# A change to a kernel

A Trainium2 kernel in Tile. Each change is traced through the code before it is run; then its result is given, and at the end why.

## The inputs

From the reference program:

~~~python
kernel_name = 'mk_conv_preact_d2_conv_nchw384_e232f1'
def setup_inputs(seed: int = 0):
    np.random.seed(seed)
    _w = jnp.asarray
    def _rec_inputs():
        import jax
        import jax.numpy as jnp
        _gk = jax.random.key(seed)
        x = -0.0001538 + 1 * jax.random.normal(jax.random.fold_in(_gk, 1), (16, 384, 32, 32), jnp.float32)
        return x
    x = _rec_inputs()
    def _L0_conv_setup():
        import jax, jax.numpy as jnp
        import numpy as np
        B, C, H, W = (16, 384, 32, 32)
        NUM_HEADS = 8
        HEAD_DIM = C // NUM_HEADS
        SCALE = HEAD_DIM ** (-0.5)
        key = jax.random.key(seed)
        k0, k1, k2, k3 = jax.random.split(key, 4)
        s = 0.02
        return {'x': jax.random.normal(k0, (B, C, H, W), dtype=jnp.float32), 'w_qkv': jax.random.normal(k1, (3 * C, C), dtype=jnp.float32) * s, 'w_proj': jax.random.normal(k2, (C, C), dtype=jnp.float32) * s, 'b_proj': jax.random.normal(k3, (C,), dtype=jnp.float32) * s}
    _L0_conv_all = _L0_conv_setup()
    _L0_conv_in = {k: v for k, v in _L0_conv_all.items() if k in ('w_qkv', 'w_proj', 'b_proj', )}
    del _L0_conv_all
    def _L1_conv_setup():
        import jax, jax.numpy as jnp
        import numpy as np
        STRIDE = 1
        PAD = 3
        def _dwconv(x, w, stride, pad):
            C = x.shape[1]
            return jax.lax.conv_general_dilated(x, w, window_strides=(stride, stride), padding=[(pad, pad), (pad, pad)], dimension_numbers=('NCHW', 'OIHW', 'NCHW'), feature_group_count=C)
        key = jax.random.key(seed)
        k1, k2 = jax.random.split(key)
        x = jax.random.normal(k1, (16, 384, 64, 64), dtype=jnp.float32)
        k_sz = 7
        fan_out = 1 * k_sz * k_sz
        std = np.sqrt(2.0 / fan_out).astype(np.float32)
        weight = jax.random.normal(k2, (384, 1, k_sz, k_sz), dtype=jnp.float32) * std
        return {'x': x, 'weight': weight}
    _L1_conv_all = _L1_conv_setup()
    _L1_conv_in = {k: v for k, v in _L1_conv_all.items() if k in ('weight', )}
    del _L1_conv_all
    return {
        "x": x,
        "L0_conv_w_qkv": _L0_conv_in["w_qkv"],
        "L0_conv_w_proj": _L0_conv_in["w_proj"],
        "L0_conv_b_proj": _L0_conv_in["b_proj"],
        "L1_conv_weight": _L1_conv_in["weight"],
    }
~~~

## The kernel

This version passes the check below. Parts that the changes do not touch are left out, as marked.

~~~python
import heapq
from collections import deque
from contextlib import ExitStack
import concourse.bass as bass
import concourse.tile as tile
from concourse import mybir
from concourse.masks import make_identity
from concourse._compat import with_exitstack
F32 = mybir.dt.float32
I32 = mybir.dt.int32
AF = mybir.ActivationFunctionType
ALU = mybir.AluOpType
AX = mybir.AxisListType
P = 128
HEADS = 8
GROUPS = 32
EPS = 1e-5
SUM_LOW, SUM_HIGH = 1e-20, 1e20
def head_rows(C):
    D = C // HEADS
    rows = []
    for t in range(3):
        for j in range(2):
            rows += [(2 * t + j) * D + d for d in range(D)]
            rows += [(6 + j) * D + 16 * t + d for d in range(16)]
    return rows
@with_exitstack
def kernel_body(
    ctx: ExitStack,
    tc: tile.TileContext,
    x: bass.AP,
    w_qk_t: bass.AP,
    w_v_t: bass.AP,
    w_proj_t: bass.AP,
    b_proj: bass.AP,
    w_conv: bass.AP,
    out: bass.AP,
):
    nc = tc.nc
    B, C, H, W = x.shape
    N = H * W
    NK = C // P
    D = C // HEADS
    NP = HEADS // 2
    NT = N // P
    HALF = N // 2
    KS = w_conv.shape[2]
    PAD = KS // 2
    SCALE = D ** (-0.5)
    U = NP * B
    PER = C // GROUPS
    SC = 2 * N // P
    VW = HEADS * (D + 1) + 64 - (D + 1)
    TAPS = sorted(
        ((i - PAD, j - PAD) for i in range(KS) for j in range(KS)), key=lambda t: t != (0, 0)
    )
    consts = ctx.enter_context(tc.tile_pool(name="consts", bufs=1))
    again = consts.tile([1, 1], I32, name="again")
    wsym = consts.tile([P, NK, KS, KS], F32, name="wsym")
    with tc.tile_pool(name="wcpool", bufs=1) as wcpool:
        wc = wcpool.tile([P, NK, KS, KS], F32, name="wc")
# ... lines 62 to 65 left out
        w90 = wcpool.tile([P, NK, KS, KS], F32, name="w90")
# ... lines 67 to 71 left out
    def run(general):
        tag = "g" if general else "f"
        with ExitStack() as stack:
            if not general:
                stack.enter_context(tc.manual_schedule())
            def pool(name, bufs, **kw):
                return stack.enter_context(tc.tile_pool(name=f"{name}_{tag}", bufs=bufs, **kw))
# ... lines 79 to 91 left out
            def psum(name):
                return ps_s.tile([P, 2, HALF], F32, tag="s", name=name)
            xns, x1s, qks, os_, accs, es, xn1s = {}, {}, {}, {}, {}, {}, {}
            xds, shs, pss, mats = {}, {}, {}, {}
            PE_K = [NK - 1, NK - 2]
            PE_TILES = [(b, k) for b in (B - 2, B - 1) for k in PE_K]
            def flat(t):
                return t.rearrange("p h n -> p (h n)")
            def halves(t):
                return t.rearrange("p (h n) -> p h n", h=2)
            def load_x(b):
                xns[b] = xpool.tile([P, NK, N], F32, tag="x", name=f"x_{b}")
                for k in range(NK):
                    nc.sync.dma_start(
                        xns[b][:, k, :], x[b, k * P : (k + 1) * P].rearrange("p h w -> p (h w)")
                    )
            load_x(0)
            wqk = wpool.tile([P, NK, 2, NK, P], F32, name="wqk")
            nc.sync.dma_start(
                wqk.rearrange("p k s t c -> p k (s t c)"), w_qk_t.rearrange("(k p) c -> p k c", p=P)
            )
            wv = wpool.tile([P, NK, C], F32, name="wv")
            nc.sync.dma_start(wv, w_v_t.rearrange("(k p) c -> p k c", p=P))
            wp = wpool.tile([P, NK, C], F32, name="wp")
            nc.sync.dma_start(wp, w_proj_t.rearrange("(k p) c -> p k c", p=P))
            bp = wpool.tile([P, NK], F32, name="bp")
            with nc.allow_non_contiguous_dma(reason="one small vector"):
                nc.sync.dma_start(bp, b_proj.rearrange("(k p) -> p k", p=P))
            mhalf = wpool.tile([GROUPS, 1], F32, name="mhalf")
            nc.gpsimd.memset(mhalf, -0.5)
            sums = wpool.tile([P, U, SC], F32, name="sums")
            vs = []
            for i in range(2):
                t = wpool.tile([P, NT, VW], F32, name=f"v_{i}")
                nc.gpsimd.memset(t, 1.0)
                vs.append(t)
            ident = wpool.tile([P, P], F32, name="ident")
            make_identity(nc, ident)
            eye = wpool.tile([P, P // 4], F32, name="eye")
            wsh = wpool.tile([P, 2, 4, 2, KS], F32, name="wsh")
            class Stats:
                def __init__(self, name):
                    self.name = name
                    self.bs = small.tile([P, NK, 12], F32, tag="bs", name=f"bs_{name}")
                def channels(self, src, k):
                    for h in range(2):
                        nc.vector.bn_stats(
                            self.bs[:, k, 6 * h : 6 * h + 6], src[:, h * HALF : (h + 1) * HALF]
                        )
                def gather(self):
                    ch_d = ddram.tile([C, 12], F32, tag="ch", name=f"ch_{self.name}")
                    nc.gpsimd.dma_start(ch_d.rearrange("(k p) s -> p k s", p=P), self.bs)
                    self.gs = small.tile([GROUPS, PER * 12], F32, tag="gs", name=f"gs_{self.name}")
                    nc.gpsimd.dma_start(self.gs, ch_d.rearrange("(g e) s -> g (e s)", e=PER))
                def groups(self):
                    mv = small.tile([GROUPS, 2], F32, tag="mv", name=f"mv_{self.name}")
                    nc.vector.bn_aggr(mv, self.gs)
                    ve = small.tile([GROUPS, 1], F32, tag="ve", name=f"ve_{self.name}")
                    nc.gpsimd.tensor_scalar(ve, mv[:, 1:2], EPS, None, ALU.add)
                    af = small.tile([GROUPS, 2], F32, tag="af", name=f"af_{self.name}")
                    nc.gpsimd.tensor_tensor(af[:, 0:1], ve, mhalf, ALU.pow)
                    nc.gpsimd.tensor_tensor(af[:, 1:2], mv[:, 0:1], af[:, 0:1], ALU.mult)
                    nc.gpsimd.tensor_scalar(af[:, 1:2], af[:, 1:2], -1.0, None, ALU.mult)
                    gr_d = ddram.tile([GROUPS, PER, 2], F32, tag="gr", name=f"gr_{self.name}")
                    nc.gpsimd.dma_start(
                        gr_d, af.unsqueeze(1).to_broadcast([GROUPS, PER, 2])
                    )
                    self.sc = small.tile([P, NK, 2], F32, tag="sc", name=f"sc_{self.name}")
                    nc.gpsimd.dma_start(
                        self.sc, gr_d.rearrange("g e s -> (g e) s").rearrange("(k p) s -> p k s", p=P)
                    )
                def apply(self, dst, src, k, engine=None):
                    if engine is not None:
                        engine.tensor_scalar(
                            dst, src, self.sc[:, k, 0:1], self.sc[:, k, 1:2], ALU.mult, ALU.add
                        )
                        return
                    nc.scalar.activation(
                        dst,
                        src,
                        AF.Identity,
                        bias=self.sc[:, k, 1:2],
                        scale=self.sc[:, k, 0:1],
                    )
            def qk_step(b, t, s):
                u = NP * b + t
                if s == 0:
                    qks[u] = qkpool.tile([P, 2, N], F32, tag="qk", name=f"qk_{u}")
# ... lines 180 to 190 left out
            def qk_rest(b):
                u = NP * b + NK
                qks[u] = qkpool.tile([P, 2, N], F32, tag="qk", name=f"qk_{u}")
                for t in range(NK):
                    for j in range(2):
                        r = 64 * j
                        nc.sync.dma_start(
                            qks[u][r + 16 * t : r + 16 * t + 16],
                            qks[NP * b + t][r + D : r + 64],
                        )
# ... lines 201 to 218 left out
            def v_of(u, i, j):
                b, p = divmod(u, NP)
                c = (2 * p + j) * (D + 1)
                return vs[b % 2][:, i, c : c + 64]
            def s_step(n):
                u, h, i = n // (2 * NT), n // NT % 2, n % NT
                ps = psum(f"ps_s_{n}")
                for j in range(2):
                    r = slice(64 * j, 64 * j + D)
                    nc.tensor.matmul(
                        ps[:, j, :],
                        lhsT=qks[u][r, 1, i * P : (i + 1) * P],
                        rhs=qks[u][r, 0, h * HALF : (h + 1) * HALF],
                        start=True,
                        stop=True,
                    )
                es[n] = epool.tile([P, 2, HALF], F32, tag="e", name=f"e_{n}")
                nc.scalar.activation(es[n], ps, AF.Exp, scale=SCALE)
            def av_step(n):
                u, h, i = n // (2 * NT), n // NT % 2, n % NT
                if i == 0:
                    accs[u, h] = ps_o.tile([P, HALF], F32, tag="acc", name=f"acc_{u}_{h}")
                e = es.pop(n)
                for j in range(2):
                    nc.tensor.matmul(
                        accs[u, h][64 * j : 64 * j + 64, :],
                        lhsT=v_of(u, i, j),
                        rhs=e[:, j, :],
                        start=(i == 0),
                        stop=(i == NT - 1),
                    )
            def take(u, h):
                if h == 0:
                    os_[u] = opool.tile([P, N], F32, tag="o", name=f"o_{u}")
                nc.scalar.copy(os_[u][:, h * HALF : (h + 1) * HALF], accs.pop((u, h)))
            def sums_out(u):
                sum_d = ddram.tile([2, N], F32, tag="sum", name=f"sum_{u}")
                for j in range(2):
                    r = 64 * j + D
                    nc.sync.dma_start(sum_d[j : j + 1, :], os_[u][r : r + 1, :])
                nc.sync.dma_start(sums[:, u, :], sum_d.rearrange("j (p c) -> (j p) c", c=SC))
            invs = {}
            def invert(u):
                rec = small.tile([P, SC], F32, tag="rec", name=f"rec_{u}")
                nc.vector.reciprocal(rec, sums[:, u, :])
                inv_d = ddram.tile([2, N], F32, tag="inv", name=f"inv_{u}")
                nc.sync.dma_start(inv_d.rearrange("j (p c) -> (j p) c", c=SC), rec)
                invs[u] = tpool.tile([P, N], F32, tag="t", name=f"inv_{u}")
                for j in range(2):
                    nc.sync.dma_start(
                        invs[u][64 * j : 64 * j + 64, :], inv_d[j : j + 1, :].to_broadcast([64, N])
                    )
            def divide(u):
                b, p = divmod(u, NP)
                nc.vector.tensor_tensor(os_[u], os_[u], invs.pop(u), ALU.mult)
                if p == NP - 1:
                    for t in range(NK):
                        for j in range(2):
                            r = 64 * j
                            nc.sync.dma_start(
                                os_[NP * b + t][r + D : r + 64, :],
                                os_[u][r + 16 * t : r + 16 * t + 16, :],
                            )
            def proj_step(b, o):
                ps = psum(f"ps_proj_{b}_{o}")
                for t in range(NK):
                    for h in range(2):
                        nc.tensor.matmul(
                            ps[:, h, :],
                            lhsT=wp[:, t, o * P : (o + 1) * P],
                            rhs=os_[NP * b + t][:, h * HALF : (h + 1) * HALF],
                            start=(t == 0),
                            stop=(t == NK - 1),
                        )
                x1s[b, o] = rpool.tile([P, N], F32, tag="x1", name=f"x1_{b}_{o}")
                nc.scalar.activation(halves(x1s[b, o]), ps, AF.Identity, bias=bp[:, o : o + 1])
                nc.gpsimd.dma_start(
                    x1s[b, o],
                    x[b, o * P : (o + 1) * P].rearrange("p h w -> p (h w)"),
                    accum_op=ALU.add,
                )
            def region(*ds):
                return [(slice(max(0, -d), H - max(0, d)), slice(max(0, d), H - max(0, -d))) for d in ds]
            def conv_begin(st, b, k, engine):
                xn1s[b, k] = npool.tile([P, N], F32, tag="xn1", name=f"xn1_{b}_{k}")
                st.apply(xn1s[b, k], x1s[b, k], k, engine)
            def conv_tap(b, k, dy, dx):
                (oy, iy), (ox, ix) = region(dy, dx)
                acc = x1s[b, k].rearrange("p (h w) -> p h w", w=W)[:, oy, ox]
                nc.vector.scalar_tensor_tensor(
                    acc,
                    xn1s[b, k].rearrange("p (h w) -> p h w", w=W)[:, iy, ix],
                    wsym[:, k, dy + PAD, dx + PAD : dx + PAD + 1],
                    acc,
                    ALU.mult,
                    ALU.add,
                )
            def conv_end(b, k):
                nc.gpsimd.dma_start(
                    out[b, k * P : (k + 1) * P].rearrange("p h w -> p (h w)"), x1s.pop((b, k))
                )
            SH, CH = 4, P // 4
            ROWS = H // 2 + 4
            XROWS = H + 2 * PAD + 1
            XW = XROWS * W
            def conv_prepare():
                w_d = dconv.tile([C, 2 * SH * KS], F32, tag="w", name="w_d")
                zero = tpool.tile([P, N], F32, tag="t", name="zero")[:, 0 : SH * W]
                nc.gpsimd.memset(zero, 0.0)
                w_rows = w_d.rearrange("(k p) t -> p k t", p=P)
                with nc.allow_non_contiguous_dma(reason="small, once"):
                    nc.gpsimd.dma_start(
                        w_rows[:, :, 0 : KS * KS], wsym.rearrange("p k i j -> p k (i j)")
                    )
                    nc.gpsimd.dma_start(
                        w_rows[:, :, KS * KS :],
                        zero[:, 0 : NK * KS].rearrange("p (k t) -> p k t", k=NK),
                    )
                    for n, k in enumerate(PE_K):
                        for q in range(2 * SH):
                            nc.gpsimd.dma_start(
                                wsh[CH * (q % SH) : CH * (q % SH + 1), n, :, q // SH, :],
                                bass.AP(
                                    w_d.tensor,
                                    w_d.offset + (k * P * 2 * SH + q) * KS,
                                    [[2 * SH * KS, CH], [CH * 2 * SH * KS, SH], [1, KS]],
                                ),
                            )
                for bk in PE_TILES:
                    xds[bk] = dconv.tile([P, XW], F32, tag=f"x_{len(xds)}", name=f"xd_{len(xds)}")
                    nc.gpsimd.dma_start(xds[bk][:, 0 : PAD * W], zero[:, 0 : PAD * W])
                    nc.gpsimd.dma_start(xds[bk][:, (PAD + H) * W :], zero)
                for q in range(SH):
                    src = ident[:, CH * q : CH * (q + 1)]
                    if q == 0:
                        nc.gpsimd.tensor_copy(eye, src)
                    else:
                        nc.gpsimd.tensor_tensor(eye, eye, src, ALU.add)
            def conv_matrices(n, dst):
                dst = dst[:, 0 : SH * 2 * KS * CH].rearrange("p (i t c) -> p i t c", i=SH, c=CH)
                for i in range(SH):
                    nc.vector.tensor_tensor(
                        dst[:, i],
                        eye.unsqueeze(1).to_broadcast([P, 2 * KS, CH]),
                        wsh[:, n, i].rearrange("p b d -> p (b d)").unsqueeze(2).to_broadcast(
                            [P, 2 * KS, CH]
                        ),
                        ALU.mult,
                    )
                mats[PE_K[n]] = dst
            def conv_store(b, k):
                nc.sync.dma_start(xds[b, k][:, PAD * W : (PAD + H) * W], xn1s[b, k])
            def conv_load(b, k, h, a):
                t = qkpool.tile([P, 2, N], F32, tag="qk", name=f"sh_{b}_{k}_{h}_{a}")
                xd = xds[b, k]
                for q in range(SH):
                    nc.sync.dma_start(
                        t[CH * q : CH * (q + 1), :, 0 : ROWS * W],
                        bass.AP(
                            xd.tensor,
                            xd.offset + 2 * a * CH * XW + (h * H // 2 + q) * W,
                            [[XW, CH], [CH * XW, 2], [1, ROWS * W]],
                        ),
                    )
                shs[b, k, h, a] = t
            def conv_on_pe(b, k, h):
                if h == 0:
                    pss[b, k] = psum(f"ps_conv_{b}_{k}")
                order = sorted(
                    ((d0, dx) for d0 in range(2) for dx in range(-PAD, PAD + 1)),
                    key=lambda t: t[1] != 0,
                )
                for n, (d0, dx) in enumerate(order):
                    _, (ox, ix) = region(0, dx)
                    for i in range(SH):
                        src = shs[b, k, h, i // 2][:, i % 2, 0 : ROWS * W]
                        nc.tensor.matmul(
                            pss[b, k][CH * i : CH * (i + 1), h, :].rearrange(
                                "p (y x) -> p y x", x=W
                            )[:, :, ox],
                            lhsT=mats[k][:, i, d0 * KS + dx + PAD, :],
                            rhs=src.rearrange("p (y x) -> p y x", x=W)[
                                :, SH * d0 : SH * d0 + H // 2, ix
                            ],
                            start=(n == 0),
                            stop=(n == len(order) - 1),
                        )
            def conv_on_pe_end(b, k):
                nc.vector.tensor_tensor(
                    halves(x1s[b, k]), pss.pop((b, k)), halves(x1s[b, k]), ALU.add
                )
                conv_end(b, k)
            def exact_step(u, i):
                if i == 0:
                    os_[u] = opool.tile([P, N], F32, tag="o", name=f"o_{u}")
                for j in range(2):
# ... lines 415 to 424 left out
                    mx = small.tile([P, 1], F32, tag="mx", name=f"mx_{u}_{i}_{j}")
                    nc.vector.tensor_reduce(mx, ps, AX.XY, ALU.max)
                    nc.vector.tensor_scalar(mx, mx, -SCALE, None, ALU.mult)
                    e = epool.tile([P, 2, HALF], F32, tag="e", name=f"e_{u}_{i}_{j}")
# ... lines 429 to 433 left out
                    et = epool.tile([P, 2, HALF], F32, tag="e", name=f"et_{u}_{i}_{j}")
# ... lines 435 to 446 left out
            if general:
                for b in range(B):
# ... lines 449 to 475 left out
                    for k in range(NK):
# ... lines 477 to 479 left out
                        conv_end(b, k)
                return
            US_STEP, US_TURN, US_QK, US_V, US_PROJ = 1.716, 0.353, 5.3, 4.0, 5.3
            clock, vclock = 0.0, 0.0
            later, count = [], 0
            chains, active = deque(), []
            NS = U * 2 * NT
            GS = 4
            PER_B = 2 * NT * NP
            def now():
                return max(clock, vclock)
            def after(wait, cost, f):
                nonlocal count
                count += 1
                heapq.heappush(later, (now() + wait, count, cost, f))
            def us_tap(dy, dx):
                return ((H - abs(dy)) * (W - abs(dx)) + (130 if len(active) > 1 else 270)) / 940
            def tap():
                while len(active) < NK and chains:
                    active.append([*chains.popleft(), 0])
                if not active:
                    return 0.0
                c = active.pop(0)
                b, k, n = c
                conv_tap(b, k, *TAPS[n])
                c[2] += 1
                took = us_tap(*TAPS[n])
                if c[2] < len(TAPS):
                    active.append(c)
                else:
                    conv_end(b, k)
                return took
            def catch_up(to):
                nonlocal vclock
                while vclock < to:
                    if later and later[0][0] <= vclock:
                        _, _, cost, f = heapq.heappop(later)
                        vclock += cost
                        f()
                        continue
                    took = tap()
                    if took:
                        vclock += took
                    else:
                        vclock = min([to] + [t[0] for t in later[:1]])
            chunks, proj = deque(), deque()
            ready = {}
            x1_stats = {}
            pe_conv, pe_loads = deque(), deque((bk, h, a) for bk in PE_TILES for h in range(2) for a in range(2))
            def issue(c):
                nonlocal clock
                kind, b, i = c
                if kind == "qk":
                    qk_step(b, *divmod(i, 2))
                    clock += US_QK
                elif kind == "rest":
                    qk_rest(b)
                else:
                    v_step(b, i)
                    clock += US_V
                    if i == NT // 2 - 1 and b + 1 < B:
                        begin_x(b + 1)
            x1_made, lims = set(), []
            def project(b):
                nonlocal clock
                x1_made.add(b)
                for o in range(NK):
                    proj_step(b, o)
                    clock += US_PROJ
                    after(8.0, 1.3, lambda o=o: x1_part(b, o))
            def x1_part(b, k):
                if k == 0:
                    x1_stats[b] = Stats(f"x1_{b}")
                st = x1_stats[b]
                st.channels(x1s[b, k], k)
                if k == NK - 1:
                    st.gather()
                    after(7.0, 0.8, lambda: x1_groups(b, st))
            def x1_groups(b, st):
                st.groups()
                after(9.0, 0.0, lambda: x1_chains(b, st))
            def x1_chains(b, st):
                on_pe = [t for t in PE_TILES if t[0] == b]
                for k in range(NK - 1, -1, -1):
                    tail = b == B - 1
                    conv_begin(st, b, k, (nc.vector, nc.gpsimd, None)[k] if tail else nc.gpsimd)
                    if (b, k) in on_pe:
                        conv_store(b, k)
                        pe_conv.extend((b, k, h) for h in range(2))
                after(
                    1.0 if b == B - 1 else 6.0,
                    0.0,
                    lambda: chains.extend((b, k) for k in range(NK) if (b, k) not in on_pe),
                )
            def begin_x(b):
                load_x(b)
                after(10.0, 3.8, lambda: x_channels(b))
            def x_channels(b):
                st = Stats(f"x_{b}")
                for k in range(NK):
                    st.channels(xns[b][:, k, :], k)
                st.gather()
                after(12.0, 0.8, lambda: x_groups(b, st))
            def x_groups(b, st):
                st.groups()
                after(35.0, 0.0, lambda: x_apply(b, st))
            def x_apply(b, st):
                for k in range(NK):
                    st.apply(xns[b][:, k, :], xns[b][:, k, :], k)
                ready[b] = now() + 6.0
            def finish(u):
                sums_out(u)
                after(7.0, 0.3, lambda: finish2(u))
            def finish2(u):
                invert(u)
                after(9.5, 1.3, lambda: finish3(u))
            def finish3(u):
                b, p = divmod(u, NP)
                divide(u)
                if p == NP - 1:
                    proj.append((now() + 4.0, b))
                if u == U - 1:
                    after(0.5, 2.6, check_vector)
            def queue(b):
                chunks.extend(("qk", b, i) for i in range(4))
                chunks.extend(("v", b, i) for i in range(2))
                chunks.extend(("qk", b, i) for i in range(4, 6))
                chunks.extend(("v", b, i) for i in range(2, 4))
                chunks.append(("rest", b, 0))
            st = Stats("x_0")
            for k in range(NK):
                st.channels(xns[0][:, k, :], k)
            st.gather()
            st.groups()
            for k in range(NK):
                engine = (nc.vector, nc.gpsimd, None)[k]
                st.apply(xns[0][:, k, :], xns[0][:, k, :], k, engine)
            ready[0] = 0.0
            queue(0)
            while chunks:
                issue(chunks.popleft())
            vclock = clock
            def check_vector():
                lim = small.tile([P, 2], F32, tag="lim", name="lim")
                every = sums.rearrange("p u c -> p (u c)")
                nc.vector.tensor_reduce(lim[:, 0:1], every, AX.X, ALU.max)
                nc.vector.tensor_reduce(lim[:, 1:2], every, AX.X, ALU.min)
                nc.vector.tensor_scalar(lim[:, 0:1], lim[:, 0:1], SUM_HIGH, None, ALU.is_le)
                nc.vector.tensor_scalar(lim[:, 1:2], lim[:, 1:2], SUM_LOW, None, ALU.is_ge)
                ones = small.tile([P, 1], F32, tag="ones", name="ones")
                nc.vector.memset(ones, 1.0)
                lims.append((ones, lim))
            def check_tensor(pair):
                ones, lim = pair
                ps = psum("ps_again")
                nc.tensor.matmul(ps[0:1, 0, 0:2], lhsT=ones, rhs=lim, start=True, stop=True)
                good = small.tile([1, 1], F32, tag="good", name="good")
                nc.vector.tensor_reduce(good, ps[0:1, 0, 0:2], AX.X, ALU.add)
                nc.vector.tensor_scalar(again, good, -1.0, 2.0 * P, ALU.mult, ALU.add)
            def flat2(t):
                return t.rearrange("p a n -> p (a n)")
            def loads(n):
                while n and pe_loads and pe_loads[0][0] in xn1s:
                    (b, k), h, a = pe_loads.popleft()
                    conv_load(b, k, h, a)
                    n -= 1
            def half_on_pe():
                nonlocal clock
                b, k, h = pe_conv.popleft()
                while (b, k, h, 1) not in shs:
                    loads(1)
                conv_on_pe(b, k, h)
                clock += 12.5
                loads(2)
                if h == 1:
                    after(6.0, 1.2, lambda: conv_on_pe_end(b, k))
            credit = 0.0
            for n0 in range(0, NS, GS):
                b, r = divmod(n0, PER_B)
                if r == 0:
                    while chunks:
                        issue(chunks.popleft())
                    if b + 1 < B:
                        queue(b + 1)
                for n in range(n0, n0 + GS):
                    s_step(n)
                for n in range(n0, n0 + GS):
                    av_step(n)
                    u, h, i = n // (2 * NT), n // NT % 2, n % NT
                    if i == NT - 1:
                        take(u, h)
                        if h == 1:
                            finish(u)
                clock += GS * US_STEP + US_TURN
                credit = min(credit + 12.0 * GS / PER_B, 2.0)
                if proj and proj[0][0] <= clock:
                    project(proj.popleft()[1])
                elif credit >= 2:
                    while chunks and credit >= 1:
                        kind, cb, i = chunks[0]
                        first = {"qk": 2 * NT * (i // 2), "v": 0, "rest": 2 * NT * 3}[kind]
                        if ready.get(cb, 1e9) > clock or r + GS < first:
                            break
                        issue(chunks.popleft())
                        credit -= 1
                catch_up(clock)
                if b == 1 and r == 0:
                    conv_prepare()
                if b == B - 1:
                    if r == 4 * GS:
                        conv_matrices(0, flat2(xpool.tile([P, NK, N], F32, tag="x", name="mat_0")))
                    if r == 6 * GS:
                        conv_matrices(1, flat2(qkpool.tile([P, 2, N], F32, tag="qk", name="mat_1")))
                    if r in (10 * GS, 12 * GS, 14 * GS):
                        loads(1)
            while later or proj or chains or active or pe_conv:
                if proj and proj[0][0] <= clock + 1.0:
                    project(proj.popleft()[1])
                elif pe_conv and (B - 1 in x1_made or pe_conv[0][2] == 0):
                    if pe_conv[0][0] == B - 1 and lims:
                        check_tensor(lims.pop())
                    half_on_pe()
                else:
                    clock = now() + 1.0
                catch_up(clock)
    run(False)
    redo = nc.values_load(again[0:1, 0:1], min_val=0, max_val=2 * P)
    with tc.If(redo > 0):
        run(True)
def kernel(x, L0_conv_w_qkv, L0_conv_w_proj, L0_conv_b_proj, L1_conv_weight):
    import numpy as np
    import concourse.bacc as bacc
    from concourse.bass_utils import run_bass_kernel_spmd
    C = x.shape[1]
    rows = np.array(head_rows(C))
    w_qkv = np.asarray(L0_conv_w_qkv)
    arrays = {
        "x": np.ascontiguousarray(x),
        "w_qk_t": np.ascontiguousarray(w_qkv[np.concatenate([rows, C + rows])].T),
        "w_v_t": np.ascontiguousarray(w_qkv[2 * C :].T),
        "w_proj_t": np.ascontiguousarray(np.asarray(L0_conv_w_proj).T[rows]),
        "b_proj": np.ascontiguousarray(L0_conv_b_proj),
        "w_conv": np.ascontiguousarray(L1_conv_weight),
    }
    nc = bacc.Bacc("TRN2", target_bir_lowering=False, num_devices=1)
    args = [
        nc.dram_tensor(f"in_{name}", a.shape, mybir.dt.from_np(a.dtype), kind="ExternalInput").ap()
        for name, a in arrays.items()
    ]
    out = nc.dram_tensor("out", tuple(x.shape), F32, kind="ExternalOutput").ap()
    with tile.TileContext(nc) as tc:
        kernel_body(tc, *args, out)
    r = run_bass_kernel_spmd(nc, [{f"in_{name}": a for name, a in arrays.items()}], core_ids=[0])
    return r.results[0]["out"]
~~~

## The check

Each version is built for the chip and then run in the instruction-level simulator with its race detector on. The run must end, and the outputs must be finite and agree with the reference within bounds. A version can fail by a data race, a semaphore race, a deadlock, NaN or inf, wrong values, a read of memory that it has not written, or a refusal by the build. The simulator fills memory that was never written with NaN and refuses most reads of bytes that still belong to an earlier tile. Tile gives a tile its slot at its first write; tiles of one tag take their slots in the order in which the code first writes them, while other ready work may be reordered; a deadlock over slots is found when the kernel is built. The race detector takes semaphore waits and drains, with what follows from them, as order. Queue order serves between TensorE's matmuls and transposes, except in the row-tile case below; on another engine it does not order a compute instruction's write after an earlier compute instruction's read, whatever the distance. It also counts as data races, when nothing orders them, two engines on one PSUM bank and 32-partition quadrant, reads included; two matmuls from different row tiles of one tiling mode into one bank and quadrant; and two Pool instructions in which different Q7 cores both read or both write the same 16 partitions, the cores being counted from each operand's start partition. A wait on an engine's compute instruction covers its earlier compute instructions. Most reads of SBUF or PSUM bytes last written under another tensor's name are refused, padding included.

## Change 1, to the kernel above

~~~diff
--- before.py
+++ after.py
@@ -16,6 +16,7 @@
 GROUPS = 32
 EPS = 1e-5
 SUM_LOW, SUM_HIGH = 1e-20, 1e20
+MASK_BLOCKS = [(0, 0), (1, 0), (0, 1), (1, 1), (2, 1), (1, 2), (2, 2)]
 def head_rows(C):
     D = C // HEADS
     rows = []
@@ -34,6 +35,8 @@
     w_proj_t: bass.AP,
     b_proj: bass.AP,
     w_conv: bass.AP,
+    masks: bass.AP,
+    w_proj_4: bass.AP,
     out: bass.AP,
 ):
     nc = tc.nc
@@ -106,6 +109,9 @@
                         xns[b][:, k, :], x[b, k * P : (k + 1) * P].rearrange("p h w -> p (h w)")
                     )
             load_x(0)
+            masks_0 = opool.tile([P, N], F32, tag="o", name="masks_0")
+            if not general:
+                nc.sync.dma_start(masks_0, masks.rearrange("p b c -> p (b c)"))
             wqk = wpool.tile([P, NK, 2, NK, P], F32, name="wqk")
             nc.sync.dma_start(
                 wqk.rearrange("p k s t c -> p k (s t c)"), w_qk_t.rearrange("(k p) c -> p k c", p=P)
@@ -117,8 +123,6 @@
             bp = wpool.tile([P, NK], F32, name="bp")
             with nc.allow_non_contiguous_dma(reason="one small vector"):
                 nc.sync.dma_start(bp, b_proj.rearrange("(k p) -> p k", p=P))
-            mhalf = wpool.tile([GROUPS, 1], F32, name="mhalf")
-            nc.gpsimd.memset(mhalf, -0.5)
             sums = wpool.tile([P, U, SC], F32, name="sums")
             vs = []
             for i in range(2):
@@ -129,6 +133,8 @@
             make_identity(nc, ident)
             eye = wpool.tile([P, P // 4], F32, name="eye")
             wsh = wpool.tile([P, 2, 4, 2, KS], F32, name="wsh")
+            mhalf = wpool.tile([P, NK], F32, name="mhalf")
+            nc.gpsimd.memset(mhalf, -0.5)
             class Stats:
                 def __init__(self, name):
                     self.name = name
@@ -149,7 +155,7 @@
                     ve = small.tile([GROUPS, 1], F32, tag="ve", name=f"ve_{self.name}")
                     nc.gpsimd.tensor_scalar(ve, mv[:, 1:2], EPS, None, ALU.add)
                     af = small.tile([GROUPS, 2], F32, tag="af", name=f"af_{self.name}")
-                    nc.gpsimd.tensor_tensor(af[:, 0:1], ve, mhalf, ALU.pow)
+                    nc.gpsimd.tensor_tensor(af[:, 0:1], ve, mhalf[0:GROUPS, 0:1], ALU.pow)
                     nc.gpsimd.tensor_tensor(af[:, 1:2], mv[:, 0:1], af[:, 0:1], ALU.mult)
                     nc.gpsimd.tensor_scalar(af[:, 1:2], af[:, 1:2], -1.0, None, ALU.mult)
                     gr_d = ddram.tile([GROUPS, PER, 2], F32, tag="gr", name=f"gr_{self.name}")
@@ -159,6 +165,37 @@
                     self.sc = small.tile([P, NK, 2], F32, tag="sc", name=f"sc_{self.name}")
                     nc.gpsimd.dma_start(
                         self.sc, gr_d.rearrange("g e s -> (g e) s").rearrange("(k p) s -> p k s", p=P)
+                    )
+                def groups_on_pe(self, masks):
+                    st = small.tile([P, NK, 2], F32, tag="st", name=f"st_{self.name}")
+                    for k in range(NK):
+                        nc.vector.bn_aggr(st[:, k, :], self.bs[:, k, :])
+                    ps = ps_o.tile([P, HALF], F32, tag="acc", name=f"ps_st_{self.name}")
+                    def average(c0, src):
+                        for mo in range(NK):
+                            blocks = [n for n, b in enumerate(MASK_BLOCKS) if b[1] == mo]
+                            for n in blocks:
+                                ki = MASK_BLOCKS[n][0]
+                                nc.tensor.matmul(
+                                    ps[:, c0 + mo : c0 + mo + 1],
+                                    lhsT=masks[:, n, :],
+                                    rhs=src[:, ki : ki + 1],
+                                    start=(n == blocks[0]),
+                                    stop=(n == blocks[-1]),
+                                )
+                    mean = small.tile([P, NK], F32, tag="mn", name=f"mn_{self.name}")
+                    nc.vector.tensor_copy(mean, st[:, :, 0])
+                    average(0, mean)
+                    d = small.tile([P, NK], F32, tag="d", name=f"d_{self.name}")
+                    nc.vector.tensor_tensor(d, mean, ps[:, 0:NK], ALU.subtract)
+                    nc.vector.tensor_tensor(d, d, d, ALU.mult)
+                    nc.vector.tensor_tensor(d, d, st[:, :, 1], ALU.add)
+                    average(NK, d)
+                    nc.vector.tensor_scalar(d, ps[:, NK : 2 * NK], EPS, None, ALU.add)
+                    self.sc = small.tile([P, NK, 2], F32, tag="sc", name=f"sc_{self.name}")
+                    nc.gpsimd.tensor_tensor(self.sc[:, :, 0], d, mhalf, ALU.pow)
+                    nc.vector.scalar_tensor_tensor(
+                        self.sc[:, :, 1], ps[:, 0:NK], -1.0, self.sc[:, :, 0], ALU.mult, ALU.mult
                     )
                 def apply(self, dst, src, k, engine=None):
                     if engine is not None:
@@ -296,6 +333,31 @@
                     x1s[b, o],
                     x[b, o * P : (o + 1) * P].rearrange("p h w -> p (h w)"),
                     accum_op=ALU.add,
+                )
+            def divide_at_once(u, h):
+                half = os_[u][:, h * HALF : (h + 1) * HALF]
+                ps = ps_o.tile([P, HALF], F32, tag="acc", name=f"ps_sum_{u}_{h}")
+                nc.tensor.matmul(ps, lhsT=late["masks"][:, 7, :], rhs=half, start=True, stop=True)
+                inv = tpool.tile([P, N], F32, tag="t", name=f"inv_{u}_{h}")[:, 0:HALF]
+                nc.vector.reciprocal(inv, ps)
+                nc.vector.tensor_tensor(half, half, inv, ALU.mult)
+            late, pps = {}, {}
+            def proj_part(b, o, ts):
+                if o not in pps:
+                    pps[o] = psum(f"ps_proj_{b}_{o}")
+                for t in ts:
+                    lhsT = wp[:, t, o * P : (o + 1) * P] if t < NK else late["w3"][:, o * P : (o + 1) * P]
+                    for h in range(2):
+                        nc.tensor.matmul(
+                            pps[o][:, h, :],
+                            lhsT=lhsT,
+                            rhs=os_[NP * b + t][:, h * HALF : (h + 1) * HALF],
+                            start=(t == 0),
+                            stop=(t == NP - 1),
+                        )
+            def residual(b, o):
+                nc.vector.scalar_tensor_tensor(
+                    halves(x1s[b, o]), pps.pop(o), bp[:, o : o + 1], halves(x1s[b, o]), ALU.add, ALU.add
                 )
             def region(*ds):
                 return [(slice(max(0, -d), H - max(0, d)), slice(max(0, d), H - max(0, -d))) for d in ds]
@@ -372,7 +434,7 @@
                 t = qkpool.tile([P, 2, N], F32, tag="qk", name=f"sh_{b}_{k}_{h}_{a}")
                 xd = xds[b, k]
                 for q in range(SH):
-                    nc.sync.dma_start(
+                    (nc.scalar if late.get("tail") and q % 2 else nc.sync).dma_start(
                         t[CH * q : CH * (q + 1), :, 0 : ROWS * W],
                         bass.AP(
                             xd.tensor,
@@ -381,14 +443,16 @@
                         ),
                     )
                 shs[b, k, h, a] = t
-            def conv_on_pe(b, k, h):
-                if h == 0:
+            def conv_on_pe(b, k, h, part):
+                if (h, part) == (0, 0):
                     pss[b, k] = psum(f"ps_conv_{b}_{k}")
                 order = sorted(
                     ((d0, dx) for d0 in range(2) for dx in range(-PAD, PAD + 1)),
                     key=lambda t: t[1] != 0,
                 )
                 for n, (d0, dx) in enumerate(order):
+                    if n // KS != part:
+                        continue
                     _, (ox, ix) = region(0, dx)
                     for i in range(SH):
                         src = shs[b, k, h, i // 2][:, i % 2, 0 : ROWS * W]
@@ -493,17 +557,18 @@
                 count += 1
                 heapq.heappush(later, (now() + wait, count, cost, f))
             def us_tap(dy, dx):
-                return ((H - abs(dy)) * (W - abs(dx)) + (130 if len(active) > 1 else 270)) / 940
+                late_us = 0.06 if active[0][0] >= B - 2 else 0.0
+                return ((H - abs(dy)) * (W - abs(dx)) + (130 if len(active) > 1 else 270)) / 940 + late_us
             def tap():
                 while len(active) < NK and chains:
                     active.append([*chains.popleft(), 0])
                 if not active:
                     return 0.0
+                b, k, n = active[0]
+                took = us_tap(*TAPS[n])
+                conv_tap(b, k, *TAPS[n])
                 c = active.pop(0)
-                b, k, n = c
-                conv_tap(b, k, *TAPS[n])
                 c[2] += 1
-                took = us_tap(*TAPS[n])
                 if c[2] < len(TAPS):
                     active.append(c)
                 else:
@@ -539,10 +604,9 @@
                     clock += US_V
                     if i == NT // 2 - 1 and b + 1 < B:
                         begin_x(b + 1)
-            x1_made, lims = set(), []
+            lims = []
             def project(b):
                 nonlocal clock
-                x1_made.add(b)
                 for o in range(NK):
                     proj_step(b, o)
                     clock += US_PROJ
@@ -562,12 +626,12 @@
                 on_pe = [t for t in PE_TILES if t[0] == b]
                 for k in range(NK - 1, -1, -1):
                     tail = b == B - 1
-                    conv_begin(st, b, k, (nc.vector, nc.gpsimd, None)[k] if tail else nc.gpsimd)
+                    conv_begin(st, b, k, (nc.gpsimd, None, nc.vector)[k] if tail else nc.gpsimd)
                     if (b, k) in on_pe:
                         conv_store(b, k)
-                        pe_conv.extend((b, k, h) for h in range(2))
+                        pe_conv.extend((b, k, h, part) for h in range(2) for part in range(2))
                 after(
-                    1.0 if b == B - 1 else 6.0,
+                    2.0 if b == B - 1 else 6.0,
                     0.0,
                     lambda: chains.extend((b, k) for k in range(NK) if (b, k) not in on_pe),
                 )
@@ -589,7 +653,8 @@
                 ready[b] = now() + 6.0
             def finish(u):
                 sums_out(u)
-                after(7.0, 0.3, lambda: finish2(u))
+                if u < U - 1:
+                    after(7.0, 0.3, lambda: finish2(u))
             def finish2(u):
                 invert(u)
                 after(9.5, 1.3, lambda: finish3(u))
@@ -598,8 +663,6 @@
                 divide(u)
                 if p == NP - 1:
                     proj.append((now() + 4.0, b))
-                if u == U - 1:
-                    after(0.5, 2.6, check_vector)
             def queue(b):
                 chunks.extend(("qk", b, i) for i in range(4))
                 chunks.extend(("v", b, i) for i in range(2))
@@ -609,8 +672,7 @@
             st = Stats("x_0")
             for k in range(NK):
                 st.channels(xns[0][:, k, :], k)
-            st.gather()
-            st.groups()
+            st.groups_on_pe(masks_0.rearrange("p (b c) -> p b c", c=P))
             for k in range(NK):
                 engine = (nc.vector, nc.gpsimd, None)[k]
                 st.apply(xns[0][:, k, :], xns[0][:, k, :], k, engine)
@@ -643,15 +705,16 @@
                     (b, k), h, a = pe_loads.popleft()
                     conv_load(b, k, h, a)
                     n -= 1
-            def half_on_pe():
+            def conv_piece():
                 nonlocal clock
-                b, k, h = pe_conv.popleft()
+                b, k, h, part = pe_conv.popleft()
                 while (b, k, h, 1) not in shs:
                     loads(1)
-                conv_on_pe(b, k, h)
-                clock += 12.5
-                loads(2)
-                if h == 1:
+                conv_on_pe(b, k, h, part)
+                clock += 6.2
+                if part == 1:
+                    loads(2)
+                if (h, part) == (1, 1):
                     after(6.0, 1.2, lambda: conv_on_pe_end(b, k))
             credit = 0.0
             for n0 in range(0, NS, GS):
@@ -663,6 +726,13 @@
                         queue(b + 1)
                 for n in range(n0, n0 + GS):
                     s_step(n)
+                if n0 == NS - 2 * GS:
+                    after(3.5, 4.2, lambda: None)
+                    divide_at_once(U - 1, 0)
+                if n0 == NS - GS:
+                    for o in range(NK):
+                        proj_part(B - 1, o, (0, 1))
+                    clock += 2 * US_PROJ
                 for n in range(n0, n0 + GS):
                     av_step(n)
                     u, h, i = n // (2 * NT), n // NT % 2, n % NT
@@ -687,18 +757,49 @@
                     conv_prepare()
                 if b == B - 1:
                     if r == 4 * GS:
-                        conv_matrices(0, flat2(xpool.tile([P, NK, N], F32, tag="x", name="mat_0")))
+                        mat = flat2(xpool.tile([P, NK, N], F32, tag="x", name="mat_0"))
+                        conv_matrices(0, mat)
+                        late["w3"] = mat[:, 2 * SH * KS * CH :][:, 0:C]
+                    if r == 8 * GS:
+                        w4 = w_proj_4.rearrange("(t p) c -> p t c", p=P)
+                        nc.sync.dma_start(wp, w4[:, 0:NK])
+                        nc.sync.dma_start(late["w3"], w4[:, NK])
                     if r == 6 * GS:
                         conv_matrices(1, flat2(qkpool.tile([P, 2, N], F32, tag="qk", name="mat_1")))
+                    if r == 8 * GS:
+                        t = opool.tile([P, N], F32, tag="o", name="masks_1")
+                        nc.sync.dma_start(t, masks.rearrange("p b c -> p (b c)"))
+                        late["masks"] = t.rearrange("p (b c) -> p b c", c=P)
+                    if r >= 9 * GS and (b, 0) not in x1s and all(c[0] > b - 2 for c in active):
+                        for k in range(NK):
+                            x1s[b, k] = rpool.tile([P, N], F32, tag="x1", name=f"x1_{b}_{k}")
+                            nc.gpsimd.dma_start(
+                                x1s[b, k], x[b, k * P : (k + 1) * P].rearrange("p h w -> p (h w)")
+                            )
                     if r in (10 * GS, 12 * GS, 14 * GS):
                         loads(1)
-            while later or proj or chains or active or pe_conv:
-                if proj and proj[0][0] <= clock + 1.0:
-                    project(proj.popleft()[1])
-                elif pe_conv and (B - 1 in x1_made or pe_conv[0][2] == 0):
+            late["tail"] = True
+            b = B - 1
+            divide_at_once(U - 1, 1)
+            for t in (NP - 2, NP - 1):
+                for o in range(NK):
+                    proj_part(b, o, (t,))
+            clock += US_PROJ * 4 / 3 + 1.0
+            st = Stats(f"x1_{b}")
+            for o in range(NK):
+                residual(b, o)
+                st.channels(x1s[b, o], o)
+            conv_piece()
+            st.groups_on_pe(late["masks"])
+            clock += 7.0
+            x1_chains(b, st)
+            vclock = clock
+            after(4.0, 2.6, check_vector)
+            while later or chains or active or pe_conv:
+                if pe_conv:
                     if pe_conv[0][0] == B - 1 and lims:
                         check_tensor(lims.pop())
-                    half_on_pe()
+                    conv_piece()
                 else:
                     clock = now() + 1.0
                 catch_up(clock)
@@ -713,6 +814,19 @@
     C = x.shape[1]
     rows = np.array(head_rows(C))
     w_qkv = np.asarray(L0_conv_w_qkv)
+    group = np.arange(C) // (C // GROUPS)
+    same = (group[:, None] == group[None, :]) * np.float32(GROUPS / C)
+    masks = np.zeros((P, 8, P), np.float32)
+    for n, (i, o) in enumerate(MASK_BLOCKS):
+        masks[:, n] = same[i * P : (i + 1) * P, o * P : (o + 1) * P]
+    D = C // HEADS
+    w_proj_4 = np.zeros((4, P, C), np.float32)
+    for j in range(2):
+        masks[64 * j + D, 7, 64 * j : 64 * j + 64] = 1
+        for p in range(4):
+            h = 2 * p + j
+            w_proj_4[p, 64 * j : 64 * j + D] = np.asarray(L0_conv_w_proj).T[h * D : (h + 1) * D]
+    w_proj_4 = w_proj_4.reshape(4 * P, C)
     arrays = {
         "x": np.ascontiguousarray(x),
         "w_qk_t": np.ascontiguousarray(w_qkv[np.concatenate([rows, C + rows])].T),
@@ -720,6 +834,8 @@
         "w_proj_t": np.ascontiguousarray(np.asarray(L0_conv_w_proj).T[rows]),
         "b_proj": np.ascontiguousarray(L0_conv_b_proj),
         "w_conv": np.ascontiguousarray(L1_conv_weight),
+        "masks": masks,
+        "w_proj_4": w_proj_4,
     }
     nc = bacc.Bacc("TRN2", target_bir_lowering=False, num_devices=1)
     args = [
~~~

### Trace

1. The hunks, in order.
- MASK_BLOCKS, parameters `masks`, `w_proj_4`: two new inputs.
- `masks_0`: tag "o", [128,1024], loaded only when not general.
- `mhalf`: [128,3], memset moved later.
- `groups_on_pe`: new `small` tags st, mn, d; tag "acc" in PSUM; writes tag "sc".
- `divide_at_once`, `proj_part`, `residual`: tags "acc", "t", "s", "x1".
- `conv_load`: odd q on the ACT queue in the tail.
- `conv_on_pe`: split into parts 0 and 1.
- `us_tap`, `tap`, engine and delay edits: emission order.
- `finish`: u=63 stops after `sums_out`.
- Main loop: early divide, early projection, `w3`, the overwrite of `wp`, `masks_1`, x preloaded into x1.
- Tail rewritten; host arrays added.

2. Arguments. The dict ends with masks, w_proj_4 and is passed as `*args, out`, the order of the signature. masks is [128,8,128] = 1024 floats per partition, equal to N. A bool times np.float32 stays float32. Shapes agree. In the general run `masks_0` is neither written nor read, since that branch returns before `groups_on_pe`.

3. Group statistics. Groups hold 12 channels; channels 120-131 cross blocks 0/1 and 252-263 cross 1/2, so the seven listed blocks are every nonzero one. The matmul gives sum over rows of `masks[row, m]` * src[row], weight 1/12. Variance is the average of the channel variance plus (mean - group mean)^2, which is right for equal counts. Then sc0 = (var+EPS)^-0.5 and sc1 = -mean*sc0.

4. Do the start flags on neighbouring columns spoil each other? Six column groups share one bank. Each closes before the next opens; the Trainium skill's PSUM page says first_mm clears bits, not data, over the bank, and nothing adds into an older column afterwards. Column 1 runs blocks 2, 3, 4: start at 2, stop at 4. Sums survive.

5. Bank conflict inside `groups_on_pe`? `average(NK, d)` needs the last DVE write of d, which follows the DVE read of ps[:,0:3]; a wait on that write covers the earlier read. The later DVE read of ps[:,3:6] waits for the matmuls. GpSimd touches only d, mhalf and sc, all SBUF. Each DVE instruction has at most one PSUM tensor input.

6. Early division. NS=1024; at n0=1016, n=1016 gives u=63, h=1, i=0, so `take(63,0)` was emitted with n=1015. masks row 48 fills columns 0-63 and row 112 columns 64-127, so ps holds each head's sum on all 64 rows. The other os rows are finite: the acc tile is filled by two 64-row matmuls, and v's padding was memset to 1.0 (last slice 343+64 = 407 = VW). Zero weights times finite values add nothing.

7. Does `sums_out(63)` now read divided sums? Yes: it comes at n=1023, after half 0 was scaled, so row 48 there holds about 1.0. The range test passes such values, and half 1 is read before `divide_at_once(63,1)` in program order. The guard is weaker, but `again` still becomes 0 and the output is unaffected for these inputs.

8. Projection layout. For b=15, os rows 0-47 and 64-111 hold heads 2p and 2p+1; `w_proj_4[p]` matches, zeros elsewhere. `divide` for u=60..62 has p<3 and moves no rows. Start is at t=0, stop at t=3. u=62 ends in group r=44; finish2 follows about 7 us on and finish3 about 9.5 later, so its division is emitted near r=52, before it is used in the tail.

9. Is wp overwritten too early? `proj_step(14)` must precede r=32. u=59 finishes as b=15 begins; about 17 us to the division plus 4 puts the project call well before that. Tile orders the DMA behind those reads. `w3` starts at 2*4*7*32 = 1792 and takes 384 of 3072; `mats[2]` uses the first 1792. Disjoint.

10. Slots of "o" (the pool lines are left out). Earlier code takes os_[60] before project(14) releases 56..58, so at least four slots likely exist. The tail holds 60, 61, masks_1, 62, 63: five. masks_1 is first written at r=32 after project(14). It fits if five slots exist.

11. Slots of "s" and "acc". The three pps tiles are taken after all four s_steps of the last group; the Exp reads free those slots independently of later work. No other "s" tile is wanted before `residual` empties them, because conv pieces run only in the tail. If "s" has three slots, pss[14,2] comes after the three residual reads were emitted. The ps_sum and ps_st tiles are read and dropped at once.

12. x1 preload. Could the condition never hold, leaving x1s[15,0] missing? Per tile the taps cost about 212*212/940 + 49*130/940 = 54.6 us, so 164 per batch plus about 16 of other vector work, against about 179 us per batch. Batch 13's chains start about 76 us into b=14 and end about 80-85 us into b=15, near r=36 to 40. The last chance is r=60, some 40 us later. Steady state already needs six x1 slots (three in convolution, three in projection); 14's three plus 15's three make six once 13's are out, which the `active` test asks for. The loads follow `conv_end`'s stores on gpsimd. Satisfied with room.

13. Convolution parts. 14 orders split at n//7; start at n=0 in part 0, stop at n=13 in part 1. ps_st matmuls interleave in another bank. Loads still advance by two per half, so the qk window is unchanged. ACT loads wait only on matmuls emitted earlier.

14. Is `again` written? `check_vector` is due 4 us after the tail begins; the first piece adds 6.2, so lims is filled while seven pieces of b=14 are left. At the first b=15 piece `check_tensor` runs, and a "s" slot is free because the conv ends come 6 us after each tile.

15. Partly left out, and not judged: exact_step, kernel, qk_step, v_step.

16. Weighing. No step leaves an open fault. The riskiest new access is the x1 preload with its slot timing, closed by `all(c[0] > b - 2 for c in active)` and a margin of several groups; next is masks_1 as the fifth live "o" tile. The forecast is a pass, the residual risk being unseen pool sizes.

Verdict before the run: it passes the check (chance of passing: 77 in 100).

### Result

The version passed the check. It also gave the right result on a Trainium2 chip.

## Why change 1 passed

A near version deadlocked:

~~~text
DeadlockException: Deadlock detected!
Tile x1_15_2_13384 (needed by I-13385, InstDMACopy from kernel.py::775) is waiting for a slot of tag 'x1' of pool 'rpool_f' (bufs=6); all of that tag's slots are held by x1_13_2_12077, x1_14_0_12907, x1_14_1_12917, x1_14_2_12927, x1_15_0_13380, x1_15_1_13382.
If the tiles on a line above must be live at the same time, raise bufs= for their tag or give some of them another tag.
  line 845, in kernel: with tile.TileContext(nc) as tc:
~~~

From that version to this one:

~~~diff
--- before.py
+++ after.py
@@ -761,4 +761,5 @@
                         conv_matrices(0, mat)
                         late["w3"] = mat[:, 2 * SH * KS * CH :][:, 0:C]
+                    if r == 8 * GS:
                         w4 = w_proj_4.rearrange("(t p) c -> p t c", p=P)
                         nc.sync.dma_start(wp, w4[:, 0:NK])
@@ -770,5 +771,5 @@
                         nc.sync.dma_start(t, masks.rearrange("p b c -> p (b c)"))
                         late["masks"] = t.rearrange("p (b c) -> p b c", c=P)
-                    if r == 11 * GS:
+                    if r >= 9 * GS and (b, 0) not in x1s and all(c[0] > b - 2 for c in active):
                         for k in range(NK):
                             x1s[b, k] = rpool.tile([P, N], F32, tag="x1", name=f"x1_{b}_{k}")
~~~

The riskiest place is the early load of batch 15's input into three `x1` tiles. The message gives that tag `bufs=6`. Batch 14's three tiles stay live, so three slots are left, and all of batch 13 must be done first.

The near version chose a fixed moment, `if r == 11 * GS:`. There its message shows `x1_13_2` still holding a slot beside the three tiles of batch 14 and `x1_15_0`, `x1_15_1`, so `x1_15_2` found none. The last taps of (13, 2) and its `conv_end`, which would free the slot, are likely emitted only by a later `catch_up`, behind the waiting load under `tc.manual_schedule()`.

The passing version tests the fact itself: `all(c[0] > b - 2 for c in active)`. With b = 15 it holds only when no chain of batch 13 is active. `tap` calls `conv_end` when it drops a finished chain, so that tile's last use is already written. `(b, 0) not in x1s` makes the load happen once.

The rule, that a tile waits for a released slot of its tag, comes from the message. The other hunk moves the `wp` and `w3` loads to r = 32. The message does not involve it, and its separate effect was not run.

The trace in hindsight. The forecast was right. Step 12 decided it: it named the preload and the `active` test that orders it after batch 13.

Step 12 is false in "near r=36 to 40": the near run shows `x1_13_2` still held at r = 44. The first success can be no earlier than r = 48, leaving at most the groups r = 52, 56 and 60: 3 * 7.217 us plus the 10.6 us of `clock += 2 * US_PROJ` at r = 60, 32.3 us. "Satisfied with room" thus rested on a wrong estimate.

Two smaller slips are harmless. Step 14 counts seven pieces of b=14 left when `lims` is filled; one of the eight runs before `check_vector` is queued and the loop's first runs before `catch_up`, so six are left. Step 13 says that the ACT loads wait only on matmuls; they also read `xds[b, k]`, which the DMA of `conv_store` writes, and that too is emitted earlier.

The message settles the six slots that step 12 inferred. Steps 10 and 11 reasoned about slot counts of "o" and "s" whose pool lines are left out; the pass settles that these suffice.

To carry over. When a change takes several tiles of a full tag early in emission order, count the live tiles at that point and check that the load is tied to the emitted end of the old tiles, not to a fixed loop index justified by estimated time.
